# A change to a kernel

A Trainium2 kernel in raw Bass. Each change is traced through the code before it is run; then its result is given, and at the end why.

## The inputs

From the reference program:

~~~python
kernel_name = 'mk_seq_postln_d1_jaxref_r8_9f8425'
~~~

The reference program's inputs, by name, type and shape:

~~~text
L0_attn_hidden_states: float32 [8, 512, 128]
L0_attn_Wq: float32 [128, 512]
L0_attn_Wk: float32 [128, 64]
L0_attn_Wv: float32 [128, 64]
L0_attn_Wo: float32 [256, 128]
L0_ffn_wqkv: float32 [2, 128, 1536]
L0_ffn_q_scale: float32 [2, 64]
L0_ffn_k_scale: float32 [2, 64]
L0_ffn_wo: float32 [2, 512, 128]
L0_ffn_ln_g: float32 [2, 128]
L0_ffn_ln_b: float32 [2, 128]
L0_ffn_w1: float32 [2, 128, 682]
L0_ffn_b1: float32 [2, 682]
L0_ffn_w2: float32 [2, 341, 128]
L0_ffn_b2: float32 [2, 128]
~~~

## The kernel

This version passes the check below. Parts that the changes do not touch are left out, as marked.

~~~python
from contextlib import ExitStack
import concourse.bass as bass
from concourse import mybir
ALU = mybir.AluOpType
ACT = mybir.ActivationFunctionType
F32 = mybir.dt.float32
F32R = mybir.dt.float32r
BF16 = mybir.dt.bfloat16
I32 = mybir.dt.int32
AX_X = mybir.AxisListType.X
P = 128
B, S, C = 8, 512, 128
TT = S // P
LN_EPS = 1e-5
H, KV, D = 8, 2, 32
G = H // KV
NQK = (H + KV) * D
NQKV = NQK + KV * D
RD = D // 4
SPLIT = 3 * D
SM_SCALE = float(D) ** -0.5
LAYERS, LH, LD, W = 2, 8, 64, 64
INNER = LH * LD
PAIRS = LH // 2
QK_SCALE = 8.0
MASKED = -1e38
HID = 341
HT = (HID + P - 1) // P
HSIZE = [min(P, HID - P * i) for i in range(HT)]
B1A, B1G, LNG, LNB, B2, NCOLS = 0, HT, 2 * HT, 2 * HT + 1, 2 * HT + 2, 2 * HT + 3
XW = S + 2
class Signal:
    def __init__(self, sem, per, lead=1, unit=1):
        self.sem, self.per, self.lead, self.unit = sem, per, lead, unit
    def at(self, n, k):
        return n * (self.per * self.unit) + (self.lead * self.per + k) * self.unit
    def past(self, n, k, back=1):
        return n * (self.per * self.unit) + ((self.lead - back) * self.per + k) * self.unit
# ... lines 39 to 42 left out
    def __init__(self, engine, sig, n, passed=None):
        self.engine, self.sig, self.n, self.count, self.passed = engine, sig, n, 0, passed
    def add(self, instruction):
        self.count += 1
        instruction.then_inc(self.sig.sem, 1)
    def settle(self):
        self.engine.wait_ge(self.sig.sem, self.sig.at(self.n, self.count))
    def settle_apart(self):
        self.settle()
        self.engine.sem_inc(self.passed, 1)
# ... lines 53 to 55 left out
def rsqrt_step(dve, chain, k, out, x, tmp, least):
    half, y, z = tmp
    chain.settle()
    if k == 0:
        step = dve.tensor_scalar(half, x, least, None, ALU.max)
    elif k == 1:
        step = dve.tensor_scalar(y.bitcast(I32), half.bitcast(I32), 1, None, ALU.logical_shift_right)
    elif k == 2:
        step = dve.tensor_scalar(z.bitcast(I32), y.bitcast(I32), -1.0, 1597463007.0, ALU.mult, ALU.add)
    elif k == 3:
        step = dve.tensor_scalar(half, half, -0.5, None, ALU.mult)
    elif (k - 4) % 3 == 0:
        step = dve.tensor_tensor(y, z, z, ALU.mult)
    elif (k - 4) % 3 == 1:
        step = dve.tensor_tensor(y, y, half, ALU.mult)
    else:
        step = dve.scalar_tensor_tensor(out=out if k == RSQRT_LINKS - 1 else z, in0=y, scalar=1.5, in1=z,
                                        op0=ALU.add, op1=ALU.mult)
    chain.add(step)
RSQRT_LINKS = 4 + 3 * 3
def layernorm_parts(dve, link, src, out, stats, mv, rstd, tmp):
    def statistics():
        for t in range(TT):
            link.add(dve.bn_stats(stats[:, t, :], src[:, t, :]))
        link.settle_apart()
        for t in range(TT):
            link.add(dve.bn_aggr(mv[:, t, :], stats[:, t, :]))
    def deviation(first=0, end=RSQRT_LINKS):
        if first == 0:
            link.settle()
            link.add(dve.tensor_scalar(rstd[:, 0, :], mv[:, :, 1], LN_EPS, None, ALU.add))
        for k in range(first, end):
            rsqrt_step(dve, link, k, rstd[:, 1, :], rstd[:, 0, :], tmp, 1e-30)
        if end == RSQRT_LINKS:
            link.settle()
    def result():
        for t in range(TT):
            link.add(dve.tensor_scalar(out[:, t, :], src[:, t, :], mv[:, t, 0:1], rstd[:, 1, t:t + 1],
                                       ALU.subtract, ALU.mult))
        link.settle_apart()
    return statistics, deviation, result
LAYERNORM_LINKS = 3 * TT + 1 + RSQRT_LINKS
def global_attention_block(nc, io, xtok, xs, ident):
    with ExitStack() as ctx:
        def sb(name, shape, dt=F32):
            return ctx.enter_context(nc.sbuf_tensor(name, shape, dt))
        signals = []
        def signal(name, per, lead=1, unit=1):
            s = Signal(ctx.enter_context(nc.semaphore(name)), per, lead, unit)
            signals.append(s)
            return s
        ps = ctx.enter_context(nc.psum_tensor("ps_a", [P, 8, 512], F32))
        S_BANK, ST_BANK, HEAD_BANK, O_BANK, DEN_BANK, TAIL_BANK = 0, 2, 4, 5, 6, 7
# ... lines 109 to 115 left out
        PIECE = {piece: k for k, piece in enumerate(HEAD)}
        FIRST_TURN = PIECE["turn", H]
# ... lines 118 to 127 left out
        WEIGHTED = {5: (0, 0, [0]), 6: (0, 0, [1]), 7: (0, 0, [2]), 0: (1, 0, [3]),
# ... lines 129 to 152 left out
        stats = sb("a_stats", [P, TT, 6])
        mv = sb("a_mv", [P, TT, 2])
        rstd = sb("a_rstd", [P, 2, TT])
# ... lines 156 to 159 left out
        passed = ctx.enter_context(nc.semaphore("passed"))
# ... lines 161 to 233 left out
            def gated(n, g):
                pool.wait_ge(rden_link.sem, rden_link.at(n, 3 * g + 3))
                pool.wait_ge(wo_done.sem, wo_done.past(n, 1))
                pool.tensor_tensor(og[:, g, :], outs[:], rden[:], ALU.mult).then_inc(og_ready.sem, 1)
# ... lines 238 to 242 left out
            def batch(n, p, cur, nxt, prev):
                if prev:
                    gated(n - 1, 0)
                if cur:
                    keep_v(n, p, 0)
                if nxt:
                    duplicate(n + 1)
                if prev:
                    gated(n - 1, 1)
                if cur:
                    keep_v(n, p, 1)
# ... lines 254 to 345 left out
            def batch(n, p, cur, nxt, prev):
                for j in range(H):
                    bn, bp, bh, has_before = before(n, p, j, cur, prev)
                    def slot(i):
                        if x := slot_piece(n, p, j, i, cur, nxt):
                            piece(*x)
                    if cur:
                        scores(n, p, j, 0)
                    if has_before:
                        max_row(bn, bh)
                    slot(0)
                    if j in WEIGHTED:
                        back, g, tiles = WEIGHTED[j]
                        if prev if back else cur:
                            for t in tiles:
                                weighted(n - back, (p + back) % 2, g, t)
                    if has_before:
                        scores_t(bn, bp, bh, [0, 1])
                    if cur:
                        scores(n, p, j, 1)
                    slot(1)
                    if has_before:
                        scores_t(bn, bp, bh, [2, 3])
                    slot(2)
                    if j == 5 and prev:
                        out_project(n - 1)
                    if j == 7 and prev:
                        turn_result(n - 1)
# ... lines 374 to 442 left out
        def _(dve):
# ... lines 444 to 495 left out
            def batch(n, p, cur, nxt, prev):
# ... lines 497 to 499 left out
                statistics, deviation, result = layernorm_parts(dve, norm, y, y, stats, mv, rstd, small)
# ... lines 501 to 538 left out
def ffn_block(nc, io, xtok, xs, ident):
    with ExitStack() as ctx:
        def sb(name, shape, dt=F32):
            return ctx.enter_context(nc.sbuf_tensor(name, shape, dt))
        signals = []
        def signal(name, per, lead=1, unit=1):
            s = Signal(ctx.enter_context(nc.semaphore(name)), per, lead, unit)
            signals.append(s)
            return s
        def tiled(name, each, unit=1):
# ... lines 549 to 551 left out
        ps = ctx.enter_context(nc.psum_tensor("ps_b", [P, 8, 512], F32))
        QK_BANK, S_BANK, O_BANK = 0, 2, 4
        BANK = {"out": 5, "v": 5, "k": 6, "p0": 6, "p1": 7, "q": 7}
        H_LAG, QK_LAG, V_LAG, Q_LAG, K_LAG, S_LAG, P_LAG, PV_LAG, OUT_LAG = 0, 0, 1, 1, 2, 2, 4, 5, 6
# ... lines 556 to 559 left out
        w1 = sb("c_w1", [P, 2 * HID])
        w2 = sb("c_w2", [P, HT, C])
        cols = sb("c_cols", [P, NCOLS])
        qs = sb("b_qs", [P, 2, LD])
        xpos = sb("b_xpos", [P, TT, 2, 2, LD])
        tab = sb("b_tab", [P, TT, 2, 2, LD])
# ... lines 566 to 568 left out
        mhalf = sb("b_mhalf", [P, 2 * LH])
# ... lines 570 to 576 left out
        v = sb("b_v", [P, TT, LH, LD])
        vmix = sb("b_vmix", [P, TT, LH, LD])
# ... lines 579 to 582 left out
        bias = sb("b_bias", [P, 2, LH])
        probs = sb("b_probs", [P, 2, LH, P])
        pT = sb("b_pT", [P, 2, 2, PAIRS, P])
# ... lines 586 to 608 stand in the diff
        consts_cast = ctx.enter_context(nc.semaphore("b_consts_cast"))
        passed = ctx.enter_context(nc.semaphore("b_passed"))
        bw_loaded = signal("bw_loaded", BW, unit=16)
        cw_loaded = signal("cw_loaded", CW, unit=16)
# ... lines 613 to 619 left out
        rot_ready = tiled("b_rot_ready", 3)
# ... lines 621 to 623 left out
        vmix_ready = tiled("b_vmix_ready", 2, unit=16)
# ... lines 625 to 634 left out
        p_turned = [tiled(f"b_p_turned{r}", 1) for r in range(2)]
        pT_ready = [tiled(f"b_pT_ready{r}", 1) for r in range(2)]
        pv_done = tiled("b_pv_done", 1)
# ... lines 638 to 675 stand in the diff
            for s in signals:
                sp.sem_inc(s.sem, s.lead * s.per * s.unit)
            sp.dma_start(xpos[:], io["xpos"].rearrange("(t p) a b d -> p t a b d", p=P)).then_inc(consts_in, 16)
            sp.dma_start(mask[:], io["mask"]).then_inc(consts_in, 16)
            def mix_v(n, t):
                sp.wait_ge(v_ready.sem, v_ready.tile(n, t, 1))
                sp.sem_inc(passed, 1)
                sp.wait_ge(pv_done.sem, pv_done.tile(n, t - 3, 1))
                sp.sem_inc(passed, 1)
                sp.wait_ge(vmix_ready.sem, vmix_ready.tile(n, t - 1, 2))
                sp.sem_inc(passed, 1)
                sp.dma_start(vmix[0:W, t], v[0:W, t]).then_inc(vmix_ready.sem, 16)
                sp.dma_start(vmix[W:P, (t + 1) % TT], v[W:P, t]).then_inc(vmix_ready.sem, 16)
# ... lines 689 to 701 stand in the diff
                sp.dma_start(w2[0:HSIZE[2], 2, :], io["w2"][l, 2 * P:HID]).then_inc(cw_loaded.sem, 16)
# ... lines 703 to 715 stand in the diff
            pool.memset(mhalf[:], -0.5).then_inc(consts_set, 1)
            pool.memset(v[:], 0.0).then_inc(consts_set, 1)
            pool.memset(vmix[:], 0.0).then_inc(consts_set, 1)
            pool.memset(kT[:], 0.0).then_inc(consts_set, 1)
            pool.wait_ge(consts_in, 32)
            for i in range(2):
                for c in range(2):
                    pool.tensor_copy(maskb[:, i, c], mask[:, i, c:c + 1, :].to_broadcast([P, PAIRS, P])).then_inc(consts_cast, 1)
            pool.tensor_copy(identb[:], ident[:]).then_inc(consts_cast, 1)
            pool.wait_ge(consts_set, SETS)
            def copy_h(n, b, t):
                pool.wait_ge(qk_done.sem, qk_done.tile(n, t - TT, 1))
                pool.wait_ge(v_done.sem, v_done.tile(n, t - TT, 1))
                pool.wait_ge(x_out.sem, x_out.past(n, 2, B))
                pool.sem_inc(passed, 1)
                pool.tensor_copy(hT[:, t, :], xs[:, b, t * P:(t + 1) * P]).then_inc(h_ready.sem, 1)
            def norms(n, t):
# ... lines 733 to 735 left out
                pool.sem_inc(passed, 1)
                pool.tensor_scalar(rn[:, t, :], ss[:, t, :], 1e-24, None, ALU.max).then_inc(rn_link.sem, 1)
                pool.wait_ge(rn_link.sem, rn_link.tile(n, t, 1))
                pool.sem_inc(passed, 1)
                pool.tensor_tensor(rn[:, t, :], rn[:, t, :], mhalf[:], ALU.pow).then_inc(rn_link.sem, 1)
            def add_queries(n, t):
                p = t % 2
                pool.wait_ge(rot_ready.sem, rot_ready.tile(n, t, 3))
                pool.wait_ge(q_turned.sem, q_turned.tile(n, t - 2, 1))
                pool.tensor_tensor(qk[:, p, 0, :], rc[:, p, 0, :], rs[:, p, 0, :], ALU.add).then_inc(q_ready.sem, 1)
            def add_keys(n, t):
                p = t % 2
                pool.wait_ge(rot_ready.sem, rot_ready.tile(n, t, 3))
                pool.wait_ge(k_turned.sem, k_turned.tile(n, t - 2, 1))
                pool.tensor_tensor(qk[:, p, 1, :], rc[:, p, 1, :], rs[:, p, 1, :], ALU.add).then_inc(k_link.sem, 1)
            def scale_keys(n, t):
                x = qk[:, t % 2, 1, :].rearrange("p (h d) -> p h d", d=LD)
                nrm = rn[:, t, LH:].rearrange("p (h o) -> p h o", o=1).to_broadcast([P, LH, LD])
                pool.wait_ge(rn_link.sem, rn_link.tile(n, t, 2))
                pool.wait_ge(k_link.sem, k_link.tile(n, t, 1))
                pool.tensor_tensor(x, x, nrm, ALU.mult).then_inc(k_link.sem, 1)
            def step(n, b, t, there):
                if there(H_LAG):
                    copy_h(n, b, t)
                if there(KADD_LAG):
                    add_keys(*back(n, t, KADD_LAG))
                    scale_keys(*back(n, t, KADD_LAG))
                if there(POW_LAG):
# ... lines 764 to 775 stand in the diff
                for j in range(2):
                    s = qs[:, j:j + 1, :].to_broadcast([P, TT, LD])
# ... lines 778 to 786 stand in the diff
            pe.wait_ge(consts_set, SETS)
            def x_bank(name):
                return ps[:, BANK[name], :]
            def project_qk(n, t):
                pe.wait_ge(h_ready.sem, h_ready.tile(n, t, 1))
                pe.wait_ge(rot_ready.sem, rot_ready.tile(n, t - 1, 3))
                for j in range(2):
                    last = pe.matmul(ps[:, QK_BANK + j, :], hT[:, t, :], wqkv[:, j * INNER:(j + 1) * INNER],
                                     start=True, stop=True)
                last.then_inc(qk_done.sem, 1)
            def project_v(n, t, there):
                if there(OUT_LAG):
                    pe.wait_ge(x_added.sem, x_added.tile(n, t + V_LAG - OUT_LAG, 2))
# ... lines 800 to 803 left out
            def turn_q(n, t, there):
# ... lines 805 to 809 left out
                for a in range(PAIRS):
                    last = pe.transpose(x_bank("q")[:, a * P:(a + 1) * P], qk[:, t % 2, 0, a * P:(a + 1) * P], ident[:])
                last.then_inc(q_turned.sem, 1)
            def turn_k(n, t, there):
# ... lines 814 to 818 left out
                for a in range(PAIRS):
                    last = pe.transpose(x_bank("k")[:, a * P:(a + 1) * P], qk[:, t % 2, 1, a * P:(a + 1) * P], ident[:])
                last.then_inc(k_turned.sem, 1)
            def scores(n, t):
# ... lines 823 to 827 left out
                for c in range(2):
                    for r in range(2):
                        rows = slice(LD * r, LD * r + LD)
# ... lines 831 to 834 left out
                for a in range(PAIRS):
                    for c, other in ((0, before), (1, odd)):
                        for r in range(2):
                            rows = slice(LD * r, LD * r + LD)
                            k = kT[rows, a, even:even + 2 * (other - even)].rearrange("p (x y) -> p x y", x=2)[:, :, 0:W]
                            out = ps[W * c:W * c + W, S_BANK + r, a * P:(a + 1) * P].rearrange("p (x y) -> p x y", x=2)
                            last = pe.matmul(out, qT[rows, t % 2, a, W * c:W * c + W], k, start=False, stop=a == PAIRS - 1)
                last.then_inc(s_done.sem, 1)
            def turn_probs(n, t, r, there):
# ... lines 844 to 854 left out
                for a in range(PAIRS):
                    last = pe.transpose(x_bank(f"p{r}")[:, a * P:(a + 1) * P], probs[:, t % 2, r * PAIRS + a, :], ident[:])
                last.then_inc(p_turned[r].sem, 1)
            def weighted(n, t):
# ... lines 859 to 862 left out
                for a in range(PAIRS):
                    for c, values in ((0, vmix), (1, v)):
                        for r in range(2):
                            last = pe.matmul(ps[LD * r:LD * r + LD, O_BANK, a * P + W * c:a * P + W * c + W],
# ... lines 867 to 869 left out
            def out_project(n, t, there):
                if there(V_LAG + 1):
                    pe.wait_ge(v_ready.sem, v_ready.tile(n, t + OUT_LAG - V_LAG - 1, 1))
                else:
                    pe.wait_ge(x_added.sem, x_added.tile(n, t - 1, 2))
                pe.wait_ge(oT_ready.sem, oT_ready.tile(n, t, 1))
                for a in range(PAIRS):
                    last = pe.matmul(x_bank("out")[:, 0:P], wo[:, a, :], oT[:, t % 2, a, :], start=(a == 0), stop=(a == PAIRS - 1))
                last.then_inc(wo_done.sem, 1)
            def step(n, b, t, there):
                if there(OUT_LAG):
                    out_project(*back(n, t, OUT_LAG), there)
                if there(PV_LAG):
                    weighted(*back(n, t, PV_LAG))
                if there(K_LAG):
                    turn_k(*back(n, t, K_LAG), there)
                if there(P_LAG):
                    turn_probs(*back(n, t, P_LAG), 1, there)
                if there(V_LAG):
                    project_v(*back(n, t, V_LAG), there)
                if there(P_LAG):
                    turn_probs(*back(n, t, P_LAG), 0, there)
                if there(S_LAG):
                    scores(*back(n, t, S_LAG))
                if there(QK_LAG):
# ... lines 895 to 962 stand in the diff
            def squares(n, t):
                act.wait_ge(qk_done.sem, qk_done.tile(n, t, 1))
                act.wait_ge(ss_ready.sem, ss_ready.tile(n, t - 2, 1))
# ... lines 966 to 980 left out
            def exponentials(n, t, r):
                act.wait_ge(bias_ready.sem, bias_ready.tile(n, t, 1))
                act.wait_ge(p_turned[r].sem, p_turned[r].tile(n, t - 2, 1))
                for a in range(PAIRS):
                    e, h = r * PAIRS + a, 2 * a + r
                    act.activation(probs[:, t % 2, e, :], ps[:, S_BANK + r, a * P:(a + 1) * P], ACT.Exp,
                                   scale=rn[:, t, h:h + 1], bias=bias[:, t % 2, e:e + 1],
# ... lines 988 to 996 left out
            def step(n, b, t, there):
                if there(Q_LAG + 1):
                    keep_qT(*back(n, t, Q_LAG + 1))
                if there(EXP_LAG):
                    exponentials(*back(n, t, EXP_LAG), 1)
                if there(K_LAG):
                    keep_kT(*back(n, t, K_LAG))
                if there(P_LAG):
                    keep_pT(*back(n, t, P_LAG), 1)
                if there(EXP_LAG):
                    exponentials(*back(n, t, EXP_LAG), 0)
                if there(PV_LAG):
                    keep_oT(*back(n, t, PV_LAG))
                if there(V_LAG):
                    keep_v(*back(n, t, V_LAG))
                if there(P_LAG):
                    keep_pT(*back(n, t, P_LAG), 0)
                if there(QK_LAG):
# ... lines 1015 to 1041 stand in the diff
            def linker(sig, n):
                return Chain(dve, sig, n, passed)
            def rotate(n, t):
                p, hd = t % 2, LD // 2
                x, c, s = (z.rearrange("p j (h d) -> p j h d", d=LD)
                           for z in (ps[:, QK_BANK:QK_BANK + 2, :], rc[:, p], rs[:, p]))
                cos = tab[:, t, :, 0:1, :].to_broadcast([P, 2, LH, LD])
                sin = tab[:, t, :, 1:2, :].to_broadcast([P, 2, LH, LD])
                dve.wait_ge(sq_ready.sem, sq_ready.tile(n, t, 1))
                dve.wait_ge(k_link.sem, k_link.tile(n, t - 2, 1))
                dve.tensor_tensor(c, x, cos, ALU.mult).then_inc(rot_ready.sem, 1)
                dve.tensor_tensor(s[:, :, :, 0:hd], x[:, :, :, hd:LD], sin[:, :, :, 0:hd], ALU.mult).then_inc(rot_ready.sem, 1)
                dve.tensor_tensor(s[:, :, :, hd:LD], x[:, :, :, 0:hd], sin[:, :, :, hd:LD], ALU.mult).then_inc(rot_ready.sem, 1)
            def square_sums(n, t):
                dve.wait_ge(sq_ready.sem, sq_ready.tile(n, t, 1))
                dve.wait_ge(rn_link.sem, rn_link.tile(n, t - TT, 2))
                dve.tensor_reduce(ss[:, t, :], sq[:, t % 2, :].rearrange("p (h d) -> p h d", d=LD), AX_X,
                                  ALU.add).then_inc(ss_ready.sem, 1)
# ... lines 1060 to 1075 left out
            def divide(n, t, r):
# ... lines 1077 to 1080 left out
                dve.tensor_tensor(x, x, rden[:, t % 2, heads, :].to_broadcast([P, PAIRS, P]), ALU.mult).then_inc(p_ready[r].sem, 1)
            def add_x(n, b, t):
                dve.wait_ge(wo_done.sem, wo_done.tile(n, t, 1))
                dve.wait_ge(h_ready.sem, h_ready.tile(n, min(t + 1, TT - 1), 1))
                for r in range(2):
                    x = xs[64 * r:64 * r + 64, b, r + t * P:r + (t + 1) * P]
                    dve.tensor_tensor(x, ps[64 * r:64 * r + 64, BANK["out"], 0:P], x, ALU.add).then_inc(x_added.sem, 1)
            def step(n, b, t, there):
                if there(MAX_LAG):
                    maxima(*back(n, t, MAX_LAG))
                if there(DIV_LAG):
                    reciprocals(*back(n, t, DIV_LAG))
                    divide(*back(n, t, DIV_LAG), 0)
                    divide(*back(n, t, DIV_LAG), 1)
                if there(MAX_LAG):
                    biases(*back(n, t, MAX_LAG))
                if there(SUM_LAG):
                    square_sums(*back(n, t, SUM_LAG))
                if there(OUT_LAG):
                    on, ot = back(n, t, OUT_LAG)
# ... lines 1101 to 1179 stand in the diff
        xtok = ctx.enter_context(nc.sbuf_tensor("xtok", [P, B * TT, C], F32))
        xs = ctx.enter_context(nc.sbuf_tensor("xs", [P, B, XW], F32))
        global_attention_block(nc, io, xtok, xs, ident)
        ffn_block(nc, io, xtok, xs, ident)
def shape_constants():
# ... lines 1185 to 1187 left out
    fr = np.arange(S, dtype=f)[:, None] * inv[None, :]
    c, s = np.cos(fr), np.sin(fr)
    rope = np.stack([np.concatenate([c, c], 1), np.concatenate([-s, s], 1)], 1).astype(f)
    half = np.arange(0, LD, 2, dtype=f)
    inv = (f(1.0) / f(10000.0) ** (half / f(LD))).astype(f)
    t = np.arange(S, dtype=f)
    fr = t[:, None] * inv[None, :]
    base = (half + f(0.4 * LD)) / f(1.4 * LD)
    power = (t - f(S // 2)) / f(W // 2)
    scale = (base[None, :] ** power[:, None]).astype(f)
    c, s = np.cos(fr), np.sin(fr)
    two = lambda a, b: np.concatenate([a, b], 1)
    q = np.stack([two(c * scale, c * scale), two(-s * scale, s * scale)], 1) * f(QK_SCALE)
    k = np.stack([two(c / scale, c / scale), two(-s / scale, s / scale)], 1)
# ... lines 1202 to 1205 left out
    same = even == slot_even
    seen = np.where(same, j <= i, j >= i)
    first = seen & ~(even & ~slot_even)
# ... lines 1209 to 1211 left out
def kernel(**inputs):
# ... lines 1213 to 1221 left out
    cols = np.zeros((LAYERS, P, NCOLS), np.float32)
    b1 = np.asarray(inputs["L0_ffn_b1"])
    for first, offset in ((B1A, 0), (B1G, HID)):
        for i, m in enumerate(HSIZE):
            cols[:, 0:m, first + i] = b1[:, offset + P * i:offset + P * i + m]
    for at, name in ((LNG, "L0_ffn_ln_g"), (LNB, "L0_ffn_ln_b"), (B2, "L0_ffn_b2")):
# ... lines 1228 to 1231 left out
    io = {k: nc.dram_tensor("in_" + k, a.shape, mybir.dt.from_np(a.dtype), kind="ExternalInput").ap()
          for k, a in arrays.items()}
    io["out"] = nc.dram_tensor("out_x", (B, S, C), F32, kind="ExternalOutput").ap()
# ... lines 1235 to 1237 left out
~~~

## The check

Each version is built for the chip and then run in the instruction-level simulator with its race detector on. The run must end, and the outputs must be finite and agree with the reference within bounds. A version can fail by a data race, a semaphore race, a deadlock, NaN or inf, wrong values, a read of memory that it has not written, or a refusal by the build. The simulator fills memory that was never written with NaN and refuses most reads of bytes that still belong to an earlier tile.

## Change 1, to the kernel above

~~~diff
--- before.py
+++ after.py
@@ -586,23 +586,16 @@
         den = sb("b_den", [P, 2, LH])
         rden = sb("b_rden", [P, 2, LH, 1])
         oT = sb("b_oT", [P, 2, PAIRS, P])
-        hc = sb("c_hT", [P, S])
         hn = sb("c_hn", [P, TT, C])
-        hg = sb("c_hg", [P, S])
+        hg = sb("c_hg", [P, 2, S])
         gelu = sb("c_gelu", [P, HT, S])
         mid = sb("c_mid", [P, HT, S])
         stats = sb("c_stats", [P, TT, 6])
         mv = sb("c_mv", [P, TT, 2])
         rstd = sb("c_rstd", [P, 2, TT])
-        lnsmall = [sb(f"c_small{i}", [P, TT])[:] for i in range(3)]
-        GROUPS = 2
-        GB = B // GROUPS
-        DVE_SHARE = 2
-        fstats = sb("f_stats", [P, B * TT, 6])
-        fmv = sb("f_mv", [P, B * TT, 2])
-        frstd = sb("f_rstd", [P, 3, B * TT])
-        fsmall = [sb(f"f_small{i}", [P, GB * TT])[:] for i in range(3)]
-        GROUP_LINKS = GB + 2 * GB * TT + 2 + RSQRT_LINKS
+        fstats = sb("f_stats", [P, TT, 6])
+        fmv = sb("f_mv", [P, 2, TT, 2])
+        frstd = sb("f_rstd", [P, 2, 3, TT])
         BW, CW = 4, 4
         consts_in = ctx.enter_context(nc.semaphore("b_consts_in"))
         consts_set = ctx.enter_context(nc.semaphore("b_consts_set"))
@@ -638,38 +631,39 @@
         oT_ready = tiled("b_oT_ready", 1)
         wo_done = tiled("b_wo_done", 1)
         x_added = tiled("b_x_added", 2)
-        hc_ready = signal("c_h_ready", 1)
-        hc_turned = signal("c_h_turned", 1)
-        ln_link = signal("c_ln_link", LAYERNORM_LINKS)
+        h_turned = signal("c_h_turned", 1)
+        ln_link = signal("c_ln_link", 3 * TT)
+        ln_rstd = signal("c_ln_rstd", 2)
         hn_turned = signal("c_hn_turned", 1)
-        hg_ready = signal("c_hg_ready", 1)
+        hg_ready = signal("c_hg_ready", 1, lead=2)
         up_done = signal("c_up_done", 2 * HT)
         gelu_ready = signal("c_gelu_ready", HT)
         mid_ready = signal("c_mid_ready", HT)
         down_done = signal("c_down_done", 1)
         x_out = signal("c_x_out", 2, lead=B)
-        f_turned = signal("f_turned", B)
-        f_link = signal("f_link", GROUPS * GROUP_LINKS)
-        f_normed = signal("f_normed", (B - DVE_SHARE) * TT)
-        f_normed_too = signal("f_normed_too", DVE_SHARE * TT)
-        f_stored = signal("f_stored", B, unit=16)
-        def over_tiles(engine, l, step):
+        f_turned = signal("f_turned", 1)
+        f_link = signal("f_link", 1 + 2 * TT)
+        f_rstd = signal("f_rstd_ready", 4, lead=2)
+        f_normed = signal("f_normed", TT, lead=2)
+        f_stored = signal("f_stored", 1, unit=16)
+        def over_tiles(engine, l, step, between=lambda i: None):
             for i in range(2 * TT):
                 step(l * B + i // TT, i // TT, i % TT, lambda lag, i=i: lag <= i)
+                between(i)
             with engine.Fori(0, B - 2) as m:
                 for t in range(TT):
-                    step(l * B + (m + 2), m + 2, t, lambda lag: True)
+                    step(m + (l * B + 2), m + 2, t, lambda lag: True)
             for i in range(OUT_LAG):
                 step(l * B + (B + i // TT), B + i // TT, i % TT, lambda lag, i=i: lag > i)
+                between(i - OUT_LAG)
         def back(n, t, lag):
             return n + (t - lag) // TT, (t - lag) % TT
-        def over_ffn(engine, l, first, batch):
-            n0 = l * B
-            first(n0)
-            with engine.Fori(0, B - 2) as b:
-                batch(n0 + b, b, left=2)
-            for left in (1, 0):
-                batch(n0 + (B - 1 - left), B - 1 - left, left)
+        FIRST_TURN, FIRST_RESULT, SECOND_TURN = 1 - OUT_LAG, 2 - OUT_LAG, 3 - OUT_LAG
+        TURN_BANK, NORM_BANK, UP_BANK, FINAL_BANK, DOWN_BANK = 0, 1, 2, 6, 7
+        def up_bank(n, i, a):
+            return UP_BANK + 2 * ((n * HT + i) % 2) + a
+        def up_before(n, i):
+            return (n * HT + i - 2) // HT, (n * HT + i - 2) % HT
         block = ctx.enter_context(nc.Block())
         @block.sync
         def _(sp):
@@ -689,13 +683,13 @@
             def step(n, b, t, there):
                 if there(MIX_LAG):
                     mix_v(*back(n, t, MIX_LAG))
-            with sp.Fori(0, LAYERS) as l:
+            for l in range(LAYERS):
                 sp.wait_ge(wo_done.sem, wo_done.at(l * B - 1, TT))
                 sp.wait_ge(tab_ready.sem, tab_ready.past(l, 6))
                 sp.dma_start(wqkv[:], io["wqkv"][l]).then_inc(bw_loaded.sem, 16)
                 sp.dma_start(wo[:], io["lwo"][l].rearrange("(a p) c -> p a c", p=P)).then_inc(bw_loaded.sem, 16)
-                sp.dma_start(qs[:, 0, :], io["qs"][bass.ds(l, 1), :].to_broadcast([P, LD])).then_inc(bw_loaded.sem, 16)
-                sp.dma_start(qs[:, 1, :], io["ks"][bass.ds(l, 1), :].to_broadcast([P, LD])).then_inc(bw_loaded.sem, 16)
+                sp.dma_start(qs[:, 0, :], io["qs"][l:l + 1, :].to_broadcast([P, LD])).then_inc(bw_loaded.sem, 16)
+                sp.dma_start(qs[:, 1, :], io["ks"][l:l + 1, :].to_broadcast([P, LD])).then_inc(bw_loaded.sem, 16)
                 sp.wait_ge(x_out.sem, x_out.at(l * B - 1, 2))
                 sp.dma_start(w1[:], io["w1"][l]).then_inc(cw_loaded.sem, 16)
                 sp.dma_start(w2[:, 0:2, :], io["w2"][l, 0:2 * P].rearrange("(a p) c -> p a c", p=P)).then_inc(cw_loaded.sem, 16)
@@ -703,13 +697,10 @@
                 sp.dma_start(cols[:], io["cols"][l]).then_inc(cw_loaded.sem, 16)
                 over_tiles(sp, l, step)
             out = io["out"].rearrange("b (t p) c -> b p t c", p=P)
-            for n in range(B):
-                if n < B - DVE_SHARE:
-                    sp.wait_ge(f_normed.sem, f_normed.at(0, (n + 1) * TT))
-                else:
-                    sp.wait_ge(f_normed_too.sem, f_normed_too.at(0, (n + 1 - (B - DVE_SHARE)) * TT))
-                sp.dma_start(out[n], xtok[:, n * TT:(n + 1) * TT, :]).then_inc(f_stored.sem, 16)
-            sp.wait_ge(f_stored.sem, f_stored.at(0, B))
+            for b in range(B):
+                sp.wait_ge(f_normed.sem, f_normed.at(b, TT))
+                sp.dma_start(out[b], xtok[:, b * TT:(b + 1) * TT, :]).then_inc(f_stored.sem, 16)
+            sp.wait_ge(f_stored.sem, f_stored.at(B - 1, 1))
         SETS = 4
         @block.gpsimd
         def _(pool):
@@ -764,12 +755,23 @@
                     norms(*back(n, t, POW_LAG))
                 if there(QADD_LAG):
                     add_queries(*back(n, t, QADD_LAG))
-            def copy_hc(n, b):
-                pool.wait_ge(x_added.sem, x_added.at(n, 2 * TT))
-                pool.wait_ge(hc_turned.sem, hc_turned.past(n, 1))
+            def scales(n):
+                pool.wait_ge(ln_link.sem, ln_link.at(n, 2 * TT))
+                pool.tensor_scalar(rstd[:, 0, :], mv[:, :, 1], LN_EPS, None, ALU.add).then_inc(ln_rstd.sem, 1)
+                pool.wait_ge(ln_rstd.sem, ln_rstd.at(n, 1))
+                pool.tensor_tensor(rstd[:, 1, :], rstd[:, 0, :], mhalf[:, 0:TT], ALU.pow).then_inc(ln_rstd.sem, 1)
+            def final_scales(n):
+                r, m = frstd[:, n % 2], fmv[:, n % 2]
+                pool.wait_ge(f_link.sem, f_link.at(n, 1 + 2 * TT))
+                pool.wait_ge(f_normed.sem, f_normed.at(n - 2, TT))
                 pool.sem_inc(passed, 1)
-                pool.tensor_copy(hc[:], xs[:, b, 0:S]).then_inc(hc_ready.sem, 1)
-            with pool.Fori(0, LAYERS) as l:
+                pool.tensor_scalar(r[:, 0, :], m[:, :, 1], LN_EPS, None, ALU.add).then_inc(f_rstd.sem, 1)
+                pool.tensor_scalar(r[:, 2, :], m[:, :, 0], -1.0, None, ALU.mult).then_inc(f_rstd.sem, 1)
+                pool.wait_ge(f_rstd.sem, f_rstd.at(n, 1))
+                pool.tensor_tensor(r[:, 1, :], r[:, 0, :], mhalf[:, 0:TT], ALU.pow).then_inc(f_rstd.sem, 1)
+                pool.wait_ge(f_rstd.sem, f_rstd.at(n, 3))
+                pool.tensor_tensor(r[:, 2, :], r[:, 2, :], r[:, 1, :], ALU.mult).then_inc(f_rstd.sem, 1)
+            def tables(l):
                 pool.wait_ge(bw_loaded.sem, bw_loaded.at(l, BW))
                 pool.wait_ge(rot_ready.sem, rot_ready.at(l * B - 1, 3 * TT))
                 hd = LD // 2
@@ -778,9 +780,18 @@
                     pool.tensor_tensor(tab[:, :, j, 0, :], xpos[:, :, j, 0, :], s, ALU.mult).then_inc(tab_ready.sem, 1)
                     pool.tensor_tensor(tab[:, :, j, 1, 0:hd], xpos[:, :, j, 1, 0:hd], s[:, :, hd:LD], ALU.mult).then_inc(tab_ready.sem, 1)
                     pool.tensor_tensor(tab[:, :, j, 1, hd:LD], xpos[:, :, j, 1, hd:LD], s[:, :, 0:hd], ALU.mult).then_inc(tab_ready.sem, 1)
+            tables(0)
+            for l in range(LAYERS):
                 over_tiles(pool, l, step)
-                with pool.Fori(0, B) as b:
-                    copy_hc(l * B + b, b)
+                for b in range(B):
+                    scales(l * B + b)
+                    if b == 1 and l < LAYERS - 1:
+                        tables(l + 1)
+                    if l == LAYERS - 1 and b >= 3:
+                        final_scales(b - 3)
+                if l == LAYERS - 1:
+                    for b in range(B - 3, B):
+                        final_scales(b)
         @block.tensor
         def _(pe):
             pe.wait_ge(consts_cast, 5)
@@ -895,68 +906,90 @@
                     project_qk(*back(n, t, QK_LAG))
                 if there(Q_LAG):
                     turn_q(*back(n, t, Q_LAG), there)
-            def turn_h(n):
-                pe.wait_ge(hc_ready.sem, hc_ready.at(n, 1))
-                pe.wait_ge(hg_ready.sem, hg_ready.past(n, 1))
+            def turn_h(n, b):
+                if b == 0:
+                    pe.wait_ge(rot_ready.sem, rot_ready.at(n + B - 1, 3 * TT))
+                pe.wait_ge(x_added.sem, x_added.at(n, 2 * TT))
+                pe.wait_ge(ln_link.sem, ln_link.past(n, 3 * TT))
+                pe.sem_inc(passed, 1)
                 for t in range(TT):
-                    last = pe.transpose(ps[:, 0, t * P:(t + 1) * P], hc[:, t * P:(t + 1) * P], ident[:])
-                last.then_inc(hc_turned.sem, 1)
+                    last = pe.transpose(ps[:, TURN_BANK, t * P:(t + 1) * P], xs[:, b, t * P:(t + 1) * P], ident[:])
+                last.then_inc(h_turned.sem, 1)
             def turn_hn(n):
-                pe.wait_ge(ln_link.sem, ln_link.at(n, ln_link.per))
+                pe.wait_ge(ln_link.sem, ln_link.at(n, 3 * TT))
+                pe.wait_ge(hg_ready.sem, hg_ready.at(n - 1, 1))
+                pe.sem_inc(passed, 1)
                 for t in range(TT):
-                    last = pe.transpose(ps[:, 0, t * P:(t + 1) * P], hn[:, t, :], ident[:])
+                    last = pe.transpose(ps[:, NORM_BANK, t * P:(t + 1) * P], hn[:, t, :], ident[:])
                 last.then_inc(hn_turned.sem, 1)
-            def up(n):
+            def up(n, b, i):
+                m = HSIZE[i]
                 pe.wait_ge(hg_ready.sem, hg_ready.at(n, 1))
-                for i in range(HT):
-                    m = HSIZE[i]
-                    for a in (1, 0):
-                        bank = 1 + 2 * i + a
-                        pe.wait_ge(mid_ready.sem, mid_ready.past(n, i + 1))
-                        pe.matmul(ps[0:m, bank, :], w1[:, a * HID + i * P:a * HID + i * P + m], hg[:],
-                                  start=True, stop=True).then_inc(up_done.sem, 1)
+                if b == 0 and i == 1:
+                    pe.wait_ge(x_added.sem, x_added.at(n + B - 1, 2 * TT))
+                k, j = up_before(n, i)
+                if k >= 0:
+                    pe.wait_ge(mid_ready.sem, mid_ready.at(k, j + 1))
+                pe.sem_inc(passed, 1)
+                for a in (1, 0):
+                    pe.matmul(ps[0:m, up_bank(n, i, a), :], w1[:, a * HID + i * P:a * HID + i * P + m], hg[:, n % 2],
+                              start=True, stop=True).then_inc(up_done.sem, 1)
             def down(n, i):
                 m = HSIZE[i]
                 pe.wait_ge(mid_ready.sem, mid_ready.at(n, i + 1))
                 if i == 0:
-                    pe.wait_ge(x_out.sem, x_out.past(n, 2))
-                last = pe.matmul(ps[:, 7, :], w2[0:m, i, :], mid[0:m, i, :], start=(i == 0), stop=(i == HT - 1))
+                    pe.wait_ge(x_out.sem, x_out.at(n - 1, 2))
+                    pe.sem_inc(passed, 1)
+                last = pe.matmul(ps[:, DOWN_BANK, :], w2[0:m, i, :], mid[0:m, i, :], start=(i == 0), stop=(i == HT - 1))
                 if i == HT - 1:
                     last.then_inc(down_done.sem, 1)
-            def ffn_first(n):
-                turn_h(n)
-                turn_hn(n)
-                turn_h(n + 1)
-            def ffn(n, b, left):
-                up(n)
-                down(n, 0)
-                if left:
-                    turn_hn(n + 1)
-                down(n, 1)
-                if left == 2:
-                    turn_h(n + 2)
-                down(n, 2)
-            with pe.Fori(0, LAYERS) as l:
-                pe.wait_ge(bw_loaded.sem, bw_loaded.at(l, BW))
-                pe.wait_ge(mid_ready.sem, mid_ready.at(l * B - 1, HT))
-                pe.wait_ge(hg_ready.sem, hg_ready.at(l * B - 1, 1))
-                pe.wait_ge(x_out.sem, x_out.at(l * B - 1, 2))
+            def turn_out(n, b):
+                pe.wait_ge(x_out.sem, x_out.at(n, 2))
+                pe.wait_ge(f_link.sem, f_link.at(b - 1, 1))
                 pe.sem_inc(passed, 1)
-                over_tiles(pe, l, step)
-                pe.wait_ge(cw_loaded.sem, cw_loaded.at(l, CW))
-                pe.wait_ge(x_added.sem, x_added.at(l * B + B - 1, 2 * TT))
-                pe.sem_inc(passed, 1)
-                over_ffn(pe, l, ffn_first, ffn)
-            pe.wait_ge(mid_ready.sem, mid_ready.at(LAYERS * B - 1, HT))
-            pe.wait_ge(hg_ready.sem, hg_ready.at(LAYERS * B - 1, 1))
-            pe.wait_ge(x_out.sem, x_out.at(LAYERS * B - 1, 2))
-            for n in range(B):
                 for t in range(TT):
                     for r in range(2):
                         half = slice(64 * r, 64 * r + 64)
-                        last = pe.matmul(ps[:, n, t * C + 64 * r:t * C + 64 * r + 64],
-                                         xs[:, n, r + t * P:r + (t + 1) * P], ident[:, half], start=True, stop=True)
+                        last = pe.transpose(ps[:, FINAL_BANK, t * C + 64 * r:t * C + 64 * r + 64],
+                                            xs[half, b, r + t * P:r + (t + 1) * P], ident[half, half])
                 last.then_inc(f_turned.sem, 1)
+            def ffn(n, b, final):
+                up(n, b, 0)
+                if b > 0:
+                    down(n - 1, 1)
+                up(n, b, 1)
+                if b > 0:
+                    down(n - 1, 2)
+                if b + 1 < B:
+                    turn_hn(n + 1)
+                if b + 2 < B:
+                    turn_h(n + 2, b + 2)
+                up(n, b, 2)
+                down(n, 0)
+                if final and b > 0:
+                    turn_out(n - 1, b - 1)
+            for l in range(LAYERS):
+                n0 = l * B
+                def between(i):
+                    if i == 0:
+                        pe.wait_ge(x_out.sem, x_out.at(n0 - 1, 2))
+                    if i == FIRST_TURN:
+                        turn_h(n0, 0)
+                    if i == FIRST_RESULT:
+                        turn_hn(n0)
+                    if i == SECOND_TURN:
+                        turn_h(n0 + 1, 1)
+                pe.wait_ge(bw_loaded.sem, bw_loaded.at(l, BW))
+                pe.wait_ge(hg_ready.sem, hg_ready.at(n0 - 1, 1))
+                pe.wait_ge(ln_link.sem, ln_link.at(n0 - 1, 3 * TT))
+                pe.sem_inc(passed, 1)
+                over_tiles(pe, l, step, between)
+                pe.wait_ge(cw_loaded.sem, cw_loaded.at(l, CW))
+                for b in range(B):
+                    ffn(n0 + b, b, l == LAYERS - 1)
+                down(n0 + B - 1, 1)
+                down(n0 + B - 1, 2)
+            turn_out(LAYERS * B - 1, B - 1)
         @block.scalar
         def _(act):
             act.wait_ge(consts_set, SETS)
@@ -1015,27 +1048,38 @@
                     squares(*back(n, t, QK_LAG))
             def scale_h(n):
                 act.wait_ge(hn_turned.sem, hn_turned.at(n, 1))
-                act.wait_ge(up_done.sem, up_done.past(n, 2 * HT))
-                act.activation(hg[:], ps[:, 0, :], ACT.Identity, scale=cols[:, LNG:LNG + 1],
+                act.wait_ge(up_done.sem, up_done.past(n - 1, 2 * HT))
+                act.activation(hg[:, n % 2], ps[:, NORM_BANK, :], ACT.Identity, scale=cols[:, LNG:LNG + 1],
                                bias=cols[:, LNB:LNB + 1]).then_inc(hg_ready.sem, 1)
-            def ffn(n, b, left):
-                for i in range(HT):
-                    m = HSIZE[i]
-                    act.wait_ge(up_done.sem, up_done.at(n, 2 * i + 1))
-                    act.wait_ge(mid_ready.sem, mid_ready.past(n, i + 1))
-                    act.activation(gelu[0:m, i, :], ps[0:m, 2 + 2 * i, :], ACT.Gelu,
-                                   bias=cols[0:m, B1G + i:B1G + i + 1]).then_inc(gelu_ready.sem, 1)
-                if left:
+            def gelus(n, i):
+                m = HSIZE[i]
+                act.wait_ge(up_done.sem, up_done.at(n, 2 * i + 1))
+                act.wait_ge(mid_ready.sem, mid_ready.past(n, i + 1))
+                act.activation(gelu[0:m, i, :], ps[0:m, up_bank(n, i, 1), :], ACT.Gelu,
+                               bias=cols[0:m, B1G + i:B1G + i + 1]).then_inc(gelu_ready.sem, 1)
+            def normalise(b):
+                act.wait_ge(f_rstd.sem, f_rstd.at(b, 4))
+                for t in range(TT):
+                    x = xtok[:, b * TT + t, :]
+                    act.activation(x, x, ACT.Identity, scale=frstd[:, b % 2, 1, t:t + 1],
+                                   bias=frstd[:, b % 2, 2, t:t + 1]).then_inc(f_normed.sem, 1)
+            def ffn(n, b, final):
+                gelus(n, 0)
+                gelus(n, 1)
+                if b + 1 < B:
                     scale_h(n + 1)
-            with act.Fori(0, LAYERS) as l:
+                gelus(n, 2)
+                if final and b >= 3:
+                    normalise(b - 3)
+            for l in range(LAYERS):
+                n0 = l * B
                 over_tiles(act, l, step)
                 act.wait_ge(cw_loaded.sem, cw_loaded.at(l, CW))
-                over_ffn(act, l, scale_h, ffn)
-            for g in range(GROUPS):
-                act.wait_ge(f_link.sem, f_link.at(0, (g + 1) * GROUP_LINKS))
-                for i in range(g * GB * TT, min((g + 1) * GB, B - DVE_SHARE) * TT):
-                    act.activation(xtok[:, i, :], xtok[:, i, :], ACT.Identity,
-                                   scale=frstd[:, 1, i:i + 1], bias=frstd[:, 2, i:i + 1]).then_inc(f_normed.sem, 1)
+                scale_h(n0)
+                for b in range(B):
+                    ffn(n0 + b, b, l == LAYERS - 1)
+            for b in range(B - 3, B):
+                normalise(b)
         @block.vector
         def _(dve):
             dve.wait_ge(consts_set, SETS)
@@ -1101,79 +1145,77 @@
                     add_x(on, b + (t - OUT_LAG) // TT, ot)
                 if there(ROT_LAG):
                     rotate(*back(n, t, ROT_LAG))
-            def begin_layernorm(n):
+            def statistics(n):
                 link = linker(ln_link, n)
-                statistics, _, _ = layernorm_parts(*layernorm_args(link))
-                dve.wait_ge(hc_turned.sem, hc_turned.at(n, 1))
-                statistics()
-            def end_layernorm(n):
-                link = linker(ln_link, n)
-                link.count = 2 * TT
-                return layernorm_parts(*layernorm_args(link))[1:]
-            def layernorm_args(link):
-                return (dve, link, ps[:, 0, :].rearrange("p (t c) -> p t c", c=C), hn, stats, mv, rstd, lnsmall)
-            def ffn_first(n):
-                begin_layernorm(n)
-                deviation, result = end_layernorm(n)
-                deviation()
+                dve.wait_ge(h_turned.sem, h_turned.at(n, 1))
+                dve.wait_ge(ln_rstd.sem, ln_rstd.past(n, 2))
+                for t in range(TT):
+                    link.add(dve.bn_stats(stats[:, t, :], ps[:, TURN_BANK, t * C:(t + 1) * C]))
+                link.settle_apart()
+                for t in range(TT):
+                    link.add(dve.bn_aggr(mv[:, t, :], stats[:, t, :]))
+            def normalise(n):
+                dve.wait_ge(ln_rstd.sem, ln_rstd.at(n, 2))
                 dve.wait_ge(hn_turned.sem, hn_turned.past(n, 1))
-                result()
-                begin_layernorm(n + 1)
+                dve.sem_inc(passed, 1)
+                for t in range(TT):
+                    dve.tensor_scalar(hn[:, t, :], ps[:, TURN_BANK, t * C:(t + 1) * C], mv[:, t, 0:1], rstd[:, 1, t:t + 1],
+                                      ALU.subtract, ALU.mult).then_inc(ln_link.sem, 1)
             def gated(n, i):
                 m = HSIZE[i]
                 dve.wait_ge(gelu_ready.sem, gelu_ready.at(n, i + 1))
                 dve.wait_ge(up_done.sem, up_done.at(n, 2 * i + 2))
                 dve.wait_ge(down_done.sem, down_done.past(n, 1))
-                dve.scalar_tensor_tensor(out=mid[0:m, i, :], in0=ps[0:m, 1 + 2 * i, :], scalar=cols[0:m, B1A + i:B1A + i + 1],
+                dve.scalar_tensor_tensor(out=mid[0:m, i, :], in0=ps[0:m, up_bank(n, i, 0), :], scalar=cols[0:m, B1A + i:B1A + i + 1],
                                          in1=gelu[0:m, i, :], op0=ALU.add, op1=ALU.mult).then_inc(mid_ready.sem, 1)
-            def ffn(n, b, left):
-                if left:
-                    deviation, result = end_layernorm(n + 1)
-                    deviation(0, 10)
-                gated(n, 0)
-                if left:
-                    deviation(10)
-                    dve.wait_ge(hn_turned.sem, hn_turned.past(n + 1, 1))
-                    result()
-                for i in range(1, HT):
-                    gated(n, i)
-                if left == 2:
-                    begin_layernorm(n + 2)
+            def put_x(n, b):
                 dve.wait_ge(down_done.sem, down_done.at(n, 1))
-                dve.wait_ge(hc_ready.sem, hc_ready.at(n, 1))
+                dve.wait_ge(h_turned.sem, h_turned.at(n, 1))
                 for r in range(2):
                     rows = slice(64 * r, 64 * r + 64)
                     x = xs[rows, b, r:r + S]
-                    dve.scalar_tensor_tensor(out=x, in0=ps[rows, 7, :], scalar=cols[rows, B2:B2 + 1], in1=x,
+                    dve.scalar_tensor_tensor(out=x, in0=ps[rows, DOWN_BANK, :], scalar=cols[rows, B2:B2 + 1], in1=x,
                                              op0=ALU.add, op1=ALU.add).then_inc(x_out.sem, 1)
-            with dve.Fori(0, LAYERS) as l:
+            def final_statistics(b):
+                link = linker(f_link, b)
+                x = xtok[:, b * TT:(b + 1) * TT, :]
+                dve.wait_ge(f_turned.sem, f_turned.at(b, 1))
+                link(dve.tensor_tensor(x, ps[:, FINAL_BANK, :].rearrange("p (t c) -> p t c", c=C), x, ALU.add))
+                for t in range(TT):
+                    link.add(dve.bn_stats(fstats[:, t, :], x[:, t, :]))
+                link.settle_apart()
+                dve.wait_ge(f_rstd.sem, f_rstd.at(b - 2, 4))
+                for t in range(TT):
+                    link.add(dve.bn_aggr(fmv[:, b % 2, t, :], fstats[:, t, :]))
+            def ffn(n, b, final):
+                if b + 1 < B:
+                    normalise(n + 1)
+                gated(n, 0)
+                gated(n, 1)
+                if b > 0:
+                    put_x(n - 1, b - 1)
+                if b + 2 < B:
+                    statistics(n + 2)
+                gated(n, 2)
+                if final and b >= 2:
+                    final_statistics(b - 2)
+            for l in range(LAYERS):
+                n0 = l * B
+                def between(i):
+                    if i == FIRST_TURN:
+                        statistics(n0)
+                    if i == FIRST_RESULT:
+                        normalise(n0)
+                    if i == SECOND_TURN:
+                        statistics(n0 + 1)
                 dve.wait_ge(tab_ready.sem, tab_ready.at(l, 6))
                 dve.sem_inc(passed, 1)
-                over_tiles(dve, l, step)
-                over_ffn(dve, l, ffn_first, ffn)
-            link = linker(f_link, 0)
-            for g in range(GROUPS):
-                tiles = range(g * GB * TT, (g + 1) * GB * TT)
-                span = slice(tiles[0], tiles[-1] + 1)
-                for n in range(g * GB, (g + 1) * GB):
-                    x = xtok[:, n * TT:(n + 1) * TT, :]
-                    dve.wait_ge(f_turned.sem, f_turned.at(0, n + 1))
-                    link(dve.tensor_tensor(x, ps[:, n, :].rearrange("p (t c) -> p t c", c=C), x, ALU.add))
-                    for i in range(n * TT, (n + 1) * TT):
-                        link.add(dve.bn_stats(fstats[:, i, :], xtok[:, i, :]))
-                link.settle_apart()
-                for i in tiles:
-                    link.add(dve.bn_aggr(fmv[:, i, :], fstats[:, i, :]))
-                link.settle()
-                link.add(dve.tensor_scalar(frstd[:, 0, span], fmv[:, span, 1], LN_EPS, None, ALU.add))
-                for k in range(RSQRT_LINKS):
-                    rsqrt_step(dve, link, k, frstd[:, 1, span], frstd[:, 0, span], fsmall, 1e-30)
-                link.settle()
-                link.add(dve.scalar_tensor_tensor(out=frstd[:, 2, span], in0=fmv[:, span, 0], scalar=-1.0,
-                                                  in1=frstd[:, 1, span], op0=ALU.mult, op1=ALU.mult))
-            for i in range((B - DVE_SHARE) * TT, B * TT):
-                dve.tensor_scalar(xtok[:, i, :], xtok[:, i, :], fmv[:, i, 0:1], frstd[:, 1, i:i + 1],
-                                  ALU.subtract, ALU.mult).then_inc(f_normed_too.sem, 1)
+                over_tiles(dve, l, step, between)
+                for b in range(B):
+                    ffn(n0 + b, b, l == LAYERS - 1)
+                put_x(n0 + B - 1, B - 1)
+            for b in range(B - 2, B):
+                final_statistics(b)
 def build(nc, io):
     with ExitStack() as ctx:
         ident = ctx.enter_context(nc.sbuf_tensor("ident_sb", [P, P], F32))
~~~

### Trace

1. Hunks in order.
- Buffers: `hc`, `lnsmall`, `fsmall` go. `hg` becomes [P,2,S], and `fstats`, `fmv`, `frstd` shrink to per-batch buffers.
- Signals: `h_turned`, `ln_rstd`, `f_rstd` are new. `ln_link`, `hg_ready`, `f_turned`, `f_link`, `f_normed`, `f_stored` change per or lead.
- `over_tiles` gains `between`. FFN banks become 0, 1, 2..5, 6, 7.
- sync: layers unrolled, one output store per batch.
- gpsimd: `scales`, `final_scales`, `tables`; `copy_hc` goes.
- tensor: `turn_h` reads `xs`, `up` rotates banks, `turn_out` fills bank 6 with 64-row transposes.
- scalar: `scale_h` double buffered, `normalise` added.
- vector: `statistics`, `normalise`, `put_x`, `final_statistics`.

2. Space. `hc` frees 2048 bytes a partition and `hg` adds 2048. The final statistics buffers shrink. No growth.

3. Does the `ln_link` count close? `statistics` gives 4+4 and `normalise` gives 4, so 12 = `3 * TT`. For n=0 the start value is 12, `scales` waits for 20 and `turn_hn` for 24. `ln_rstd` starts at 2, and `past(0,2)` is 2. For n=1, `settle_apart` waits for 28, which includes all four `normalise(0)` increments, so `bn_aggr` cannot overwrite `mv` under them. The wait on `ln_rstd.past(n, 2)` orders `stats` after the earlier aggregation. These close.

4. Is `hg_ready` with lead 2 consistent? It starts at 2. `turn_hn(0)` waits for 2, `up(0)` for 3, `turn_hn(1)` for 3. `scale_h(n)` waits for `up_done.past(n - 1, 2 * HT)` = 6n, which means `up(n-2)` has finished; slot n%2 is free exactly then. Closed.

5. Layer drain. `OUT_LAG` is 6, so the turns come at drain steps i=1, 2, 3. `turn_h(n0, 0)` writes bank 0, a QK bank, after `rot_ready.at(n + B - 1, 3 * TT)`. Rotation waits for `sq_ready`, so the scalar read is covered too. ROT_LAG is left out, but `turn_q` at lag 1 needs rotated values, so rotation comes by drain step 0.
gpsimd goes from its drain to `scales(n0)` without needing a later tensor step, so `turn_hn(n0)` at i=2 is fed: vector's `normalise(n0)` follows only its own step 2. No cycle appears.

6. Do FFN banks meet attention leftovers? For n=0, `up` i=0 takes banks 2 and 3, whose last readers precede the probability transposes and hence `out_project`. At i=1 it takes 4 and 5; bank 5 is read by `add_x`, closed by `x_added.at(n + B - 1, 2 * TT)`. At i=2 it takes 2 and 3 after `mid_ready.at(0, 1)`. For n=1, i=0, `up_before` gives (0,1), the same pair of banks. For n=15, i=2 it gives (15,0). `mid_ready` follows the GELU read through `gelu_ready`. Bank 7 is closed by `x_out.at(n - 1, 2)`.

7. Entry to layer 1. Step 0 only projects into banks 0 and 1, behind `ln_link.at(7, 12)` and `hg_ready.at(7, 1)`. Before step 1, `between(0)` waits for `x_out.at(7, 2)`, covering banks 2 to 7. `tables(1)` runs at b=1 of layer 0; it needs `bw_loaded`, whose loads need only `wo_done.at(7, TT)` and `tab_ready.past(1, 6)`, neither of which waits for anything that gpsimd issues later. No deadlock.

8. FFN steady trip n. Tensor issues up(n,0), down(n-1,1), up(n,1), down(n-1,2), turn_hn(n+1), turn_h(n+2), up(n,2), down(n,0). Vector's `gated(n, 0)` waits for `down_done(n-1)`, whose matmuls wait only for `mid_ready` of n-1. `put_x(n-1)` comes after `gated(n, 1)`, fed by up(n,1); down(n,0) then waits for that `x_out`. The order is acyclic. `put_x` waits for `h_turned`, protecting `turn_h`'s read of `xs`.

9. Final stage counts. `f_link` per 9: the add gives 1 (the call form is left out, and was used the same way), stats 4, aggregates 4. `f_rstd` starts at 8; `final_statistics(2)` waits for 12, meaning `final_scales(0)` is done. `f_normed` starts at 8; the b=0 store waits for 12, four scalar writes; b=7 waits for 40. `final_scales(2)` waits for 12. In the last trip, `turn_out(14, 6)` waits for `f_link.at(5, 1)`, issued at the end of vector's ffn 7 once up(15,2) has been fed. No cycle.

10. Operands of `turn_out`: is the half transpose legal and right? `xs[half, b, ...]` is [64,128], `ident[half, half]` is a 64×64 identity, and the output is [128,64] in fp32. Row start 0 or 64 is permitted. The values are right: the two halves fill columns 0..63 and 64..127 of each token tile.

11. Which array rows do these use? The removed form was a matmul with all 128 partitions of `xs` and `ident[:, half]`, one full row tile. The new form is `xs[half, ...]`: r=0 uses rows 0..63, and r=1 uses rows 64..127. Both write `ps[:, FINAL_BANK, ...]`, bank 6, over all four partition quadrants. For t=0 the outputs are columns 0..63 and 64..127, then 128..191 for r=0 again: eight alternating transposes with no wait between them; only `last.then_inc` signals.

12. Does tensor queue order cover that? The Trainium skill's tensor engine page says matmuls on different row groups run concurrently, starting about 4 ns apart. Its PSUM page says different row tiles may not access one bank at the same time, that software must order them, and that overlapping writes into one bank × quadrant raise a collision. Disjoint columns do not help. Ordered completion does not remove overlap of 64-column streams.

13. Does the surrounding code respect this? `scores` uses `rows = slice(LD * r, ...)` but writes `S_BANK + r`, one bank per row tile. `weighted` uses `ps[LD * r:LD * r + LD, O_BANK, ...]`, separate quadrants. `turn_h` and `turn_hn` take full 128-row inputs. Only `turn_out` puts two row tiles in one bank, so nothing closes the suspicion.

14. Remaining places. gpsimd's `f_rstd.at(n, 1)` protects `r[:, 0]`, and `at(n, 3)` protects both inputs of the last multiply. `mhalf[:, 0:TT]` was set at the start. All `fmv` and `frstd` bytes are written before use.

15. Weighing. Counts, buffer reuse and cross-engine order hold. The open fault is the bank 6 conflict between the two row tiles in `turn_out`, met first in layer 1 at b=1. Whether the simulator's detector models it is the main uncertainty; values would otherwise agree. The forecast is a reported PSUM bank conflict.

Verdict before the run: it fails with a data race (chance of passing: 42 in 100).

### Result

The version failed with a data race.

~~~text
PsumBankConflict: PSUM bank conflict (core 0): PE WRITE(ps_b) and the earlier PE WRITE(ps_b) both use PSUM bank 6, partitions 0-31, and nothing orders them: the earlier instruction is PE instruction #5733 and engine PE is only synchronized with PE instructions through #5721. PSUM collision: two Tensor Engine matmuls from different row tiles (stationary operands at SBUF partitions 0 and 64, tiling mode 64x128) write the same PSUM bank quadrant (partitions 0-127 and 0-127) without ordering. The PE array runs different row tiles of one tiling mode concurrently; on trn2 this is NRT error 1004 (PSUM_COLLISION) at 4 or more fp32 columns per matmul and silently wrong sums at 1-2 columns.
Prior Instruction I-7590 :  PE Matmult out=[dt.float32@ps_b_set+3072:[[4096, 128], [1, 64]]] in=[dt.float32@ident_sb_set:[[128, 64], [1, 64]], dt.float32@xs_set:[[4112, 64], [1, 128]]] start_tensor_calc=True stop_tensor_calc=True is_transpose=True tile_size=(64, 128) tile_position=(0, 0) 
Current Instruction I-7591 :  PE Matmult out=[dt.float32@ps_b_set+3136:[[4096, 128], [1, 64]]] in=[dt.float32@ident_sb_set+8256:[[128, 64], [1, 64]], dt.float32@xs_set+263169:[[4112, 64], [1, 128]]] start_tensor_calc=True stop_tensor_calc=True is_transpose=True tile_size=(64, 128) tile_position=(64, 0) 
~~~

## Trying a fix

Steps 11 to 13 found this fault in `turn_out`. I-7590 and I-7591 are its r=0 and r=1 transposes, at tile positions (0, 0) and (64, 0), both writing bank 6. A repair needs one row tile: `xs` over all 128 partitions, times `ident[:, half]`.

~~~diff
--- before.py
+++ after.py
@@ -951,6 +951,6 @@
                     for r in range(2):
                         half = slice(64 * r, 64 * r + 64)
-                        last = pe.transpose(ps[:, FINAL_BANK, t * C + 64 * r:t * C + 64 * r + 64],
-                                            xs[half, b, r + t * P:r + (t + 1) * P], ident[half, half])
+                        last = pe.matmul(ps[:, FINAL_BANK, t * C + 64 * r:t * C + 64 * r + 64],
+                                         xs[:, b, r + t * P:r + (t + 1) * P], ident[:, half], start=True, stop=True)
                 last.then_inc(f_turned.sem, 1)
             def ffn(n, b, final):
~~~

All eight products use one full row tile, so queue order covers their writes to bank 6. The identity columns select the same 64 channels. Reading the other half of `xs` adds one edge column, which the passing kernel also read, and `x_out.at(n, 2)` covers both halves. No count or buffer changes. The remaining risk is a fault in the final statistics or stores that the first error hid; their counts close, so a pass is likely. Chance of passing: 86 in 100.

The patched version passed the check.

The run bears out the row-tile conflict and also exercises the final-stage counts that the first failure hid; the patched version was not run on a chip. The patch cures the fault: all eight products share one row tile. It gives up the change's 64-row transposes. "A repair needs one row tile" is too strong: separate banks or an explicit wait would also do. No second printed place needs mending.

## Why change 1 failed

The deciding rule stands in the Trainium skill's PSUM page: TensorE writes from different row tiles of one tiling mode may not meet in one bank × quadrant, and software must keep them apart. Before the change, each product contracted all 128 partitions of `xs[:, n, ...]` with `ident[:, half]`. That single row tile protected these lines. A chip would be harmed too: at 64 columns the page gives error 1004.

The trace in hindsight. The forecast was right, and steps 11 and 12 decided it. Step 15's place, layer 1 at b=1, agrees with the printed operands.

Two side claims are false. Step 8 says the matmuls behind `down_done(n-1)` "wait only for `mid_ready` of n-1". `down(n-1, 0)` also waits for `x_out.at(n - 2, 2)`. That comes from the `put_x` in the preceding vector trip, so the acyclic finding stands.

Step 6 says bank 7 is closed by `x_out.at(n - 1, 2)`. For b=0 that wait is already met: it equals the start value 16 at n=0, and at n=8 `between(0)` had waited for it. So it says nothing of the attention stage's last reads of bank 7. Those are closed by the tensor engine's own wait for `pT_ready` in `weighted`, which it passes before `up(n, 0, 1)` and so before `down(n, 0)`. This takes it that `weighted` waits for `pT_ready`, in lines that are left out.

Step 9 rests on a left-out call form, and step 13's "Only `turn_out`" on partly unseen bodies. The first result settles the doubt about whether the checker models row tiles. The patched version passed with the final-stage counts unchanged, which supports step 9.

To carry over. When a full 128-partition matmul or transpose is split into pieces on smaller row tiles, of 64 or 32 rows, list each piece's input start partition beside its output bank and quadrants.
